# A change to a kernel

A Trainium2 kernel in Tile for eight cores. Each change is traced through the code before it is run; then its result is given, and at the end why.

## The inputs

From the reference program:

~~~python
kernel_name = 'mk_adaln_ffn_d2_seqx_r8_6ee376'
~~~

The reference program's inputs, by name, type and shape, before any split over the cores:

~~~text
x: bfloat16 [32, 128, 128]
fside_BxS_0: bfloat16 [32, 128]
cond_1024: bfloat16 [32, 128]
L0_cond_coeffs: bfloat16 [3, 3, 3]
L0_ffn_Wg: bfloat16 [128, 8]
L0_ffn_bg: bfloat16 [8]
L0_ffn_W1: bfloat16 [8, 128, 256]
L0_ffn_b1: bfloat16 [8, 256]
L0_ffn_W2: bfloat16 [8, 256, 128]
L0_ffn_b2: bfloat16 [8, 128]
L1_cond_Wx: bfloat16 [128, 128]
L1_cond_Wh: bfloat16 [128, 128]
L1_cond_b: bfloat16 [128]
L1_ffn_ln_scale: bfloat16 [128]
L1_ffn_ln_bias: bfloat16 [128]
L1_ffn_gate_w: bfloat16 [8, 128]
L1_ffn_Wg: bfloat16 [8, 128, 256]
L1_ffn_Wu: bfloat16 [8, 128, 256]
L1_ffn_Wd: bfloat16 [8, 256, 128]
L1_ffn_sWg: bfloat16 [128, 256]
L1_ffn_sWu: bfloat16 [128, 256]
L1_ffn_sWd: bfloat16 [256, 128]
~~~

## The kernel

This version passes the check below. Parts that the changes do not touch are left out, as marked.

~~~python
# ... lines 1 to 6 stand in the diff
AF = mybir.ActivationFunctionType
OP = mybir.AluOpType
AX = mybir.AxisListType
E = 8
D = 128
NB = 32
# ... lines 13 to 19 stand in the diff
        "x": (b, None, None),
        "fside_BxS_0": (b, None),
        "cond_1024": (b, None),
    }
def _bc(ap, n):
    return ap.unsqueeze(len(ap.shape)).to_broadcast(list(ap.shape) + [n])
def _top2_gates(nc, pool, pre, lg, inv_t, eps, gt, w):
    v = nc.vector
    t3 = lambda n: pool.tile([128, 2, E], F32, name=pre + n)
    t2 = lambda n: pool.tile([128, 2], F32, name=pre + n)
    z, s2, rd = t2("z"), t2("s2"), t2("rd")
    mx, d, th, sel, den, ex, es = (t3(n) for n in "mx d th sel den ex es".split())
    for r in range(2):
        v.max(out=mx[:, r, :], in_=lg[:, r, :])
    yield
    w.tensor_tensor(d[:], lg, _bc(mx[:, :, 0], E), OP.subtract)
    yield
    v.tensor_tensor(sel[:], lg, _bc(mx[:, :, 1], E), OP.is_ge)
    yield
    nc.scalar.activation(th[:], d[:], AF.Tanh, scale=0.5 * inv_t)
    yield
    v.tensor_scalar(den[:], th[:], -1.0, 1.0, OP.mult, OP.add)
    yield
    v.reciprocal(den[:], den[:])
    w.tensor_scalar(ex[:], th[:], 1.0, None, OP.add)
    yield
    w.tensor_tensor(ex[:], ex[:], den[:], OP.mult)
    yield
    w.tensor_tensor(es[:], ex[:], sel[:], OP.mult)
    yield
    v.tensor_reduce(z[:], ex[:], AX.X, OP.add)
    v.tensor_reduce(s2[:], es[:], AX.X, OP.add)
    yield
    v.scalar_tensor_tensor(rd[:], z[:], float(eps), s2[:], OP.mult, OP.add)
    yield
    v.reciprocal(rd[:], rd[:])
    yield
    w.tensor_tensor(gt, es[:], _bc(rd[:], E), OP.mult)
    yield
def kernel(tc, ins, outs):
    nc = tc.nc
    out = outs[0]
    v, s, pe, g = nc.vector, nc.scalar, nc.tensor, nc.gpsimd
    const_np = np.zeros((128, 152), ml_dtypes.bfloat16)
    const_np[:, :128] = np.eye(128)
    mask_np = np.zeros((128, 12), np.float32)
    for n in range(4):
# ... lines 67 to 74 left out
    with tc.sbuf_pool(name="const", bufs=1) as cp, tc.sbuf_pool(name="work", bufs=1) as wp, \
            tc.sbuf_pool(name="rot", bufs=3) as rp, tc.psum_pool(name="ps", bufs=1) as pp:
        def bank(i, shape=(128, 512), dt=F32, name="bk"):
            return pp.tile(list(shape), dt, name=name, tag=f"k{i}", bufs=1)
        s.preload_act_table(AF.Gelu)
# ... lines 80 to 82 left out
        CT = cp.tile([128, 152], BF, name="CT")
        nc.scalar.dma_start(out=CT[:], in_=const_d[:])
        nc.sync.dma_start(out=FC[0][:], in_=f[:, :].unsqueeze(1).to_broadcast([4, 9, 128]))
        I = CT[:, 0:128]
# ... lines 87 to 91 left out
        X = [cp.tile([128, 2, D], BF, name=f"X{h}") for h in range(2)]
        xv_ = [ins["x"][2 * h:2 * h + 2, :, :].flatten().rearrange("(p r d) -> p r d", p=128, r=2) for h in range(2)]
        Wx = cp.tile([128, 128], BF, name="Wx")
        Wh = cp.tile([128, 128], BF, name="Wh")
        nc.scalar.dma_start(out=X[0][:], in_=xv_[0])
# ... lines 97 to 101 left out
        bgp = cp.tile([128, 2, E], BF, name="bgp")
        v.memset(bgp[:], 0.0)
        nc.gpsimd.dma_start(out=bpad[0:1, :], in_=ins["L1_cond_b"][:].unsqueeze(0))
        nc.gpsimd.dma_start(out=X[1][:], in_=xv_[1])
        W1 = cp.tile([128, E, 256], BF, name="W1")
        W2 = cp.tile([128, E, 2, D], BF, name="W2")
# ... lines 108 to 110 left out
        b2r = cp.tile([8, D], BF, name="b2r")
        nc.sync.dma_start(out=Wh[:], in_=ins["L1_cond_Wh"][:, :])
# ... lines 113 to 116 left out
        nc.sync.dma_start(out=W2[:, 4:8], in_=w2v[:, 4:8])
        nc.sync.dma_start(out=b2r[:], in_=ins["L0_ffn_b2"][:, :])
        Wg0 = cp.tile([128, E], BF, name="Wg0")
        nc.gpsimd.dma_start(out=Wg0[:], in_=ins["L0_ffn_Wg"][:, :])
        nc.gpsimd.dma_start(out=bgp[0:1, :, :], in_=ins["L0_ffn_bg"][:].unsqueeze(0).to_broadcast([2, E]).unsqueeze(0))
        hc4 = cp.tile([4, 128], BF, name="hc4")
        nc.gpsimd.dma_start(out=hc4[:], in_=c[:, :])
        gwr = cp.tile([8, 128], BF, name="gwr")
        nc.gpsimd.dma_start(out=gwr[:], in_=ins["L1_ffn_gate_w"][:, :])
        lnr = cp.tile([2, 128], BF, name="lnr")
        nc.gpsimd.dma_start(out=lnr[0:1, :], in_=ins["L1_ffn_ln_scale"][:].unsqueeze(0))
        nc.gpsimd.dma_start(out=lnr[1:2, :], in_=ins["L1_ffn_ln_bias"][:].unsqueeze(0))
        Wg = cp.tile([128, 9, 256], BF, name="Wg")
        Wu = cp.tile([128, 9, 256], BF, name="Wu")
        Wd = cp.tile([128, 9, 2, D], BF, name="Wd")
        nc.gpsimd.dma_start(out=Wg[:, 8, :], in_=ins["L1_ffn_sWg"][:, :])
        nc.gpsimd.dma_start(out=Wu[:, 8, :], in_=ins["L1_ffn_sWu"][:, :])
        nc.gpsimd.dma_start(out=Wd[:, 8], in_=ins["L1_ffn_sWd"][:, :].rearrange("(p c) d -> p c d", c=2))
        nc.gpsimd.dma_start(out=Wg[:, 0:8, :], in_=ins["L1_ffn_Wg"][:, :, :].rearrange("e d h -> d e h"))
        nc.gpsimd.dma_start(out=Wu[:, 0:8, :], in_=ins["L1_ffn_Wu"][:, :, :].rearrange("e d h -> d e h"))
        nc.gpsimd.dma_start(out=Wd[:, 0:8], in_=ins["L1_ffn_Wd"][:, :, :].rearrange("e (p c) d -> p e c d", c=2))
        e0 = cp.tile([128, 128], BF, name="e0")
        v.memset(e0[:], 0.0)
        v.memset(e0[0:1, :], 1.0)
        ones16 = cp.tile([128, 256], BF, name="ones16")
        v.memset(ones16[:], 1.0)
        one1 = cp.tile([128, 1], F32, name="one1")
        v.memset(one1[:], 1.0 / 128)
        mh = cp.tile([128, 2], F32, name="mh")
        g.memset(mh[:], -0.5)
        m128 = cp.tile([128, 128], F32, name="m128")
        g.memset(m128[:], 1.0 / 128)
        F36 = cp.tile([36, 3, 128], BF, name="F36")
        G36 = cp.tile([36, 2, 256], BF, name="G36")
        b1T = cp.tile([128, 2, 8], F32, name="b1T")
        h0T = cp.tile([128, 4], FP16, name="h0T")
        class Half:
            pass
        a, b = Half(), Half()
        for h, z in enumerate((a, b)):
            z.h = h
            z.xT = cp.tile([128, 256], BF, name=f"xT{h}")
            z.dW = cp.tile([128, 256], BF, name=f"dW{h}")
            z.gt0 = cp.tile([128, 2, E], F32, name=f"gtA{h}")
            z.gt1 = cp.tile([128, 2, E], F32, name=f"gtB{h}")
            z.yT = cp.tile([128, 256], BF, name=f"yT{h}")
            z.xp = cp.tile([128, 256], FP16, name=f"xp{h}")
# ... lines 164 to 170 stand in the diff
            wz = bank(k, name="wz")
            for _ in range(n):
                pe.matmul(wz[:], dz[:, 0:128], dz[:], start=True, stop=True)
        def powers():
            s.activation(y1[0][:], FC[0][:], AF.Identity, scale=mk[:, 0:1], bias=mk[:, 1:2])
            s.activation(y2[0][:], FC[0][:], AF.Identity, scale=mk[:, 2:3], bias=mk[:, 3:4])
            v.tensor_scalar(y1[1][:], FC[1][:], mk[:, 4:5], mk[:, 5:6], OP.mult, OP.add)
            v.tensor_scalar(y2[1][:], FC[1][:], mk[:, 6:7], mk[:, 7:8], OP.mult, OP.add)
            gtab(0)
            gtab(1)
            for i in (2, 1, 0):
                v.scalar_tensor_tensor(F36[:, i, :], y1[0][:], cf[:, i:i + 1], y2[0][:], OP.mult, OP.mult)
        def gtab(n):
            gv = G36[:, n // 2].rearrange("p (c n q) -> p n c q", c=2, n=2)[:, n % 2]
            v.scalar_tensor_tensor(gv, y1[1][:].rearrange("p (q c) -> p c q", c=2), mk[:, 8 + n:9 + n],
                                   y2[1][:].rearrange("p (q c) -> p c q", c=2), OP.mult, OP.mult)
        def transp(z):
            wps = bank((1, 4)[z.h], (128, 256), BF, name="wps")
            for r in range(2):
                pe.transpose(wps[:, r * 128:(r + 1) * 128], X[z.h][:, r, :], I)
            s.copy(z.xT[:], wps[:])
        def cond(z):
            h = z.h
            P01 = bank(6, (128, 2, 256), name="P01")
            P2 = bank(5, (128, 256), name="P2")
            for i in (2, 1, 0):
                pe.matmul(P2[:] if i == 2 else P01[:, i, :], F36[:, i, :], G36[:, h, :], start=True, stop=True)
            yield
            ta = wp.tile([128, 256], F32, name=f"ta{h}")
            v.tensor_tensor(ta[:], z.xT[:], P2[:], OP.mult)
            yield
            v.tensor_tensor(ta[:], ta[:], P01[:, 1, :], OP.add)
            yield
            v.tensor_tensor(ta[:], ta[:], z.xT[:], OP.mult)
            yield
            v.tensor_tensor(z.dW[:], ta[:], P01[:, 0, :], OP.add)
# ... lines 207 to 213 stand in the diff
                pe.matmul(lp[:, r, :], z.dW[:, r * 128:(r + 1) * 128], Wg0[:], start=False, stop=r == 1,
                          skip_group_check=True)
            lg = wp.tile([128, 2, E], F32, name=f"lg{h}")
            v.tensor_copy(lg[:], lp[:])
            yield
            yield from _top2_gates(nc, wp, f"a{h}", lg[:], 1.0 / 5.0, 1e-9, z.gt0[:], v)
            z.gb = wp.tile([128, 2, E], BF, name=f"gb0{h}")
# ... lines 221 to 245 stand in the diff
                for cc in range(2):
                    pe.matmul(dst[:, r, :], hh[:, cc, r * 128:(r + 1) * 128], W2[:, e, cc, :],
                              start=cc == 0, stop=cc == 1)
        def prod0(z, e):
            n = 1 if e >= 6 else 2
            z.pr[e] = rp.tile([128, n, 2, D], BF, name="pr", tag="pr")
            gv_ = z.gt0[:, :, e:e + n].rearrange("p r e -> p e r")
            src = z.oe.pop(e)[:]
            v.tensor_tensor(z.pr[e][:], src.unsqueeze(1) if n == 1 else src, _bc(gv_, D), OP.mult)
        def accum0(z, e):
            if z.yp is None:
                z.yp = bank(7, (128, 256), name="yp")
            pr = z.pr.pop(e)
            for k in range(1 if e >= 6 else 2):
                for r in range(2):
# ... lines 261 to 277 stand in the diff
                    prod0(z, 6)
                    accum0(z, 2)
                yield
                gelu0(z, e, 1)
# ... lines 282 to 289 stand in the diff
                yield
        def tail0(z):
            accum0(z, 4)
            yield
# ... lines 294 to 304 stand in the diff
            yield
            xp = bank(6 if z.h == 0 else 1, (128, 256), name="xp")
            pe.matmul(xp[:], Wx[:], z.xT[:], start=True, stop=False)
            pe.matmul(xp[:], bpad[:], ones16[:], start=False, stop=False)
            pe.matmul(xp[:], Wx[:], z.yT[:], start=False, stop=True)
            v.tensor_scalar(z.xp[:], xp[:], 60000.0, -60000.0, OP.min, OP.max)
            yield
        def classes(ap):
            return ap.rearrange("p (c n q ch) -> p ch c n q", c=2, n=2, ch=2)
        def sweep_bank(z, stop, k):
            ps = bank(k, (128, 8, 2, NB), name="step")
            xv = classes(z.xT[:])
            for ch in range(2):
                pe.matmul(ps[:, 2 * ch:2 * ch + 2], Wx[:], xv[:, ch], start=ch == 0, stop=False, skip_group_check=True)
            pe.matmul(ps[:, 0:4], bpad[:], ones16[:], start=False, stop=stop, skip_group_check=True)
            return ps
        def cls(ap, k):
            return ap.rearrange("p (c n q ch) -> p c ch n q", c=2, n=2, ch=2)[:, k % 2, k // 2]
        def steps(z, ps, prev, last, end, mid=None):
            for k in range(4):
                if prev is not None:
                    pe.matmul(ps[:, k], Wh[:], prev, start=False, stop=True, skip_group_check=True)
                if last:
                    dst = cls(z.H[:], k)
                elif k == 3:
                    dst = end[:, :, 1:1 + NB]
# ... lines 331 to 411 stand in the diff
                    hi, lo = fg[:, 0, :], fg[:, 1, :]
                    sv = sa[:].rearrange("p r d -> p (r d)")
                    v.tensor_copy(hi, sv)
                    v.tensor_tensor(lo, sv, hi, OP.subtract)
# ... lines 416 to 426 stand in the diff
            gw = cp.tile([128, 8], F32, name="gw")
            v.tensor_copy(gw[:], gwp)
            ln = cp.tile([128, 2], F32, name="ln")
            v.tensor_copy(ln[:], lnp)
            gs = cp.tile([128, 8], F32, name="gs")
            v.tensor_scalar(gs[:], gw[:], ln[:, 0:1], None, OP.mult)
# ... lines 433 to 441 stand in the diff
            v.tensor_copy(Rt[:, 0:8], gc[:])
            v.tensor_tensor(Rt[:, 9:17], gc[:], Rt[:, 0:8], OP.subtract)
            v.memset(Rt[:, 8:9], 1.0 / 128)
            v.tensor_copy(cb[:], cb_p)
# ... lines 446 to 457 stand in the diff
                pe.matmul(rl[:, r, 0:8], z.H[:, cs], Rt[:, 9:17], start=False, stop=False, skip_group_check=True)
# ... lines 459 to 465 stand in the diff
            w.tensor_tensor(var[:], rs[:, :, 9], var[:], OP.subtract)
            yield
            w.tensor_scalar(var[:], var[:], 1e-5, None, OP.add)
            yield
            g.tensor_tensor(var[:], var[:], mh[:], OP.pow)
            yield
            lg = wp.tile([128, 2, E], F32, name=f"lgb{h}")
            w.tensor_tensor(lg[:], rs[:, :, 0:8], _bc(var[:], E), OP.mult)
# ... lines 474 to 584 stand in the diff
            with tc.collective(replica_groups=[list(range(8))], shared_outs=[every[:]], sems=1) as cc_:
                (recv,) = cc_.sems
                cc_.remote_dma_broadcast_einops(every[:], z.mine[:].rearrange("p r d -> p (r d)"), remote_sem=recv,
                                                repeat="R p f -> S p R f")
                cc_.wait_inc(recv, 16, acquire=[every[:]])
            ov = out[:, :, :].rearrange("(R h n) t d -> h R (n t d)", R=8, h=2)[h].rearrange("R (p f) -> p R f", p=128)
            nc.sync.dma_start(out=ov, in_=every[:])
        def step(gen, n=1):
            ok = True
            for _ in range(n):
                ok = next(gen, 0) is None
            return ok
        def drain(*gens):
            gens = list(gens)
            while gens:
                gens = [q for q in gens if step(q)]
        ET = mybir.EngineType
        with tc.manual_schedule(engines={ET.PE, ET.Activation, ET.DVE}):
            warm(8)
            powers()
            transp(a)
            ca, cb_, ga, gb = cond(a), cond(b), guess(a), guess(b)
            step(ca)
            step(ga)
            transp(b)
            step(ca)
            warm(1)
            gtab(2)
            step(ga)
            step(gb)
            step(ca)
            b1p = bank(1, (128, 2, 8), name="b1p")
            for cc in range(2):
                pe.matmul(b1p[:, cc, :], b1r[:, cc::2], I[0:8, 0:8], start=True, stop=True)
            warm(1)
            step(ga)
            step(gb)
            step(ca)
            warm(1)
            drain(ca)
            v.tensor_copy(b1T[:], b1p[:])
# ... lines 626 to 632 stand in the diff
            step(l0a, 1)
            step(gb)
            gtab(3)
            step(rt, 2)
            h0p = bank(4, (128, 4), name="h0p")
            pe.matmul(h0p[:], hc4[:], I[0:4, 0:4], start=True, stop=True)
            v.tensor_scalar(h0T[:], h0p[:], 60000.0, -60000.0, OP.min, OP.max)
            for z in (a, b):
                for i in range(2):
                    g.tensor_copy(z.ends[i][:, :, 0:1], h0T[:, 2 * z.h:2 * z.h + 2].unsqueeze(2))
            step(l0a, 1)
            step(cb_)
            step(rt, 1)
            step(cb_)
            step(l0a, 1)
            step(rt, 3)
            step(cb_)
            step(rt, 2)
            step(l0a, 1)
            step(cb_)
            drain(rt)
            drain(cb_)
            rtb = router0(b)
# ... lines 656 to 727 stand in the diff
~~~

## The check

Each version is built for the chip and then run in the instruction-level simulator with its race detector on. The run must end, and the outputs must be finite and agree with the reference within bounds. A version can fail by a data race, a semaphore race, a deadlock, NaN or inf, wrong values, a read of memory that it has not written, or a refusal by the build. The simulator fills memory that was never written with NaN and refuses most reads of bytes that still belong to an earlier tile. Tile gives a tile its slot at its first write; tiles of one tag take their slots in the order in which the code first writes them, while other ready work may be reordered; a deadlock over slots is found when the kernel is built.

## Change 1, to the kernel above

~~~diff
--- before.py
+++ after.py
@@ -1,6 +1,6 @@
 import numpy as np
 import ml_dtypes
-from concourse import mybir
+from concourse import bass, mybir
 F32 = mybir.dt.float32
 BF = mybir.dt.bfloat16
 FP16 = mybir.dt.float16
@@ -13,7 +13,7 @@
 W = 2 * NB
 SWEEPS = 5
 TOL = 2.0 ** -9
-POOL_E = (4, 5)
+POOL_I = ((), (4, 6))
 def input_shard_spec():
     b = ("core_a", "core_b", "hbm")
     return {
@@ -164,7 +164,7 @@
             z.H = cp.tile([128, 256], FP16, name=f"H{h}")
             z.ends = [cp.tile([128, 2, NB + 1], FP16, name=f"end{h}{i}") for i in range(2)]
             z.mine = cp.tile([128, 2, D], BF, name=f"mine{h}")
-            z.oes = {}
+            z.yp, z.u, z.hh, z.oe, z.pr = None, {}, {}, {}, {}
         y1 = [wp.tile([36, 128], BF, name=f"y1{i}") for i in range(2)]
         y2 = [wp.tile([36, 128], BF, name=f"y2{i}") for i in range(2)]
         def warm(n, k=0):
@@ -207,7 +207,7 @@
             yield
         def router0(z):
             h = z.h
-            lp = bank(7, (128, 2, E), name="lp")
+            lp = bank((7, 6)[z.h], (128, 2, E), name="lp")
             pe.matmul(lp[:].rearrange("p r e -> p (r e)"), e0[:], bgp[:].rearrange("p r e -> p (r e)"), start=True,
                       stop=False, skip_group_check=True)
             for r in range(2):
@@ -221,25 +221,25 @@
             v.tensor_copy(z.gb[:], z.gt0[:])
             yield
         def gates_t(z):
-            gTp = bank(5 if z.h == 0 else 2, (8, 256), name="gTp")
+            gTp = bank((5, 6)[z.h], (8, 256), name="gTp")
             for r in range(2):
                 pe.matmul(gTp[:, r * 128:(r + 1) * 128], z.gb[:, r, :], I, start=True, stop=True)
             z.gT = wp.tile([8, 256], BF, name=f"gT{z.h}")
             v.tensor_copy(z.gT[:], gTp[:])
         def up0(z, e):
             z.u[e] = bank(e % 2, (128, 2, 256), name="u")
-            z.hh[e] = rp.tile([128, 2, 256], BF, name="h0", tag="h0")
+            z.hh[e] = rp.tile([128, 2, 256], BF, name="h0", tag="h0", bufs=5)
             for cc in range(2):
                 pe.matmul(z.u[e][:, cc, :], W1[:, e, cc::2], z.dW[:], start=True, stop=True)
         def gelu0(z, e, cc):
             s.activation(z.hh[e][:, cc, :], z.u[e][:, cc, :], AF.Gelu, bias=b1T[:, cc, e:e + 1])
         def down0(z, e):
             if e >= 6:
-                z.oe[e] = bank(((3, 4), (4, 0))[z.h][e - 6], (128, 2, D), name="oe")
+                z.oe[e] = bank(((3, 4), (2, 3))[z.h][e - 6], (128, 2, D), name="oe")
                 dst = z.oe[e]
             else:
                 if e % 2 == 0:
-                    z.oe[e] = bank(((3, 4, 2), (3, 4, 3))[z.h][e // 2], (128, 2, 2, D), name="oe")
+                    z.oe[e] = bank(((3, 4, 2), (2, 3, 4))[z.h][e // 2], (128, 2, 2, D), name="oe")
                 dst = z.oe[e - e % 2][:, e % 2]
             hh = z.hh.pop(e)
             for r in range(2):
@@ -261,17 +261,16 @@
                     pe.matmul(z.yp[:, r * 128:(r + 1) * 128], pr[:, k, r, :], I, start=e + k + r == 0, stop=False,
                               skip_group_check=True)
         def experts0(z):
-            z.yp, z.u, z.hh, z.oe, z.pr = None, {}, {}, {}, {}
             up0(z, 0)
             yield
-            prods = ({3: (0,), 4: (2,), 6: (4,)}, {4: (0,), 5: (2,), 6: (4,)})[z.h]
             for e in range(E):
                 gelu0(z, e, 0)
                 if e + 1 < E:
                     up0(z, e + 1)
-                if e == (6, 7)[z.h]:
+                else:
+                    up0(b, 0)
+                if e == 6:
                     gates_t(z)
-                if e == 6:
                     accum0(z, 0)
                 if e == 7:
                     down0(z, 6)
@@ -282,8 +281,8 @@
                 z.u.pop(e)
                 if 0 < e < 7:
                     down0(z, e - 1)
-                for p in prods.get(e, ()):
-                    prod0(z, p)
+                if e in (3, 4, 6):
+                    prod0(z, {3: 0, 4: 2, 6: 4}[e])
                 if e == 7:
                     down0(z, 7)
                     prod0(z, 7)
@@ -294,11 +293,12 @@
             pe.matmul(z.yp[:], b2r[:], z.gT[:], start=False, stop=False, skip_group_check=True)
             accum0(z, 6)
             yield
+            z.ps = sweep_bank(z, False, 5 + z.h)
+            yield
             accum0(z, 7)
             yv, pv = classes(z.yT[:]), classes(z.yp[:])
             for ch in range(2):
                 v.tensor_copy(yv[:, ch], pv[:, ch])
-            z.ps = sweep_bank(z, False, 5 if z.h == 0 else 2)
             yield
             for ch in range(2):
                 pe.matmul(z.ps[:, 2 * ch:2 * ch + 2], Wx[:], yv[:, ch], start=False, stop=False, skip_group_check=True)
@@ -331,81 +331,80 @@
                 else:
                     st = rp.tile([128, 2, NB], FP16, name="st", tag=f"st{z.h}")
                     dst = st[:]
+                if k == 3 and mid:
+                    mid()
                 s.activation(dst, ps[:, k], AF.Tanh)
                 prev = dst
-                if k == 2 and mid:
-                    mid()
                 yield
         def guess(z):
             yield from steps(z, sweep_bank(z, True, 2 + z.h), None, False, z.ends[1])
-        def fill(z, k):
-            ps = bank(k, (128, 8, 2, NB), name="step")
+        def fill(z, ps):
             xv = classes(z.xp[:])
             for ch in range(2):
                 pe.matmul(ps[:, 2 * ch:2 * ch + 2], I, xv[:, ch], start=ch == 0, stop=False, skip_group_check=True)
-            return ps
         def rnn(z):
-            def mid():
-                z.nps = fill(z, (6, 5)[w % 2])
             for w in range(SWEEPS):
-                yield from steps(z, z.ps, z.ends[(w + 1) % 2][:, :, 0:NB], w == SWEEPS - 1, z.ends[w % 2],
-                                 mid if w < SWEEPS - 1 else None)
-                z.ps = z.nps
+                h0, h1 = (slice(4 * q, 4 * q + 4) for q in (w % 2, 1 - w % 2))
+                yield from steps(z, z.ps[:, h0], z.ends[(w + 1) % 2][:, :, 0:NB], w == SWEEPS - 1, z.ends[w % 2],
+                                 (lambda: fill(z, z.ps[:, h1])) if w < SWEEPS - 1 else None)
         def verify(zs):
             d = wp.tile([128, 2, 2, NB - 1], F32, name="vd")
+            cn = wp.tile([128, 2], F32, name="vc")
             for z in zs:
                 v.tensor_tensor(d[:, z.h], cls(z.H[:], 3)[:, :, 0:NB - 1], z.ends[SWEEPS % 2][:, :, 1:NB], OP.subtract)
+                v.tensor_reduce(cn[:, z.h:z.h + 1], d[:, z.h].rearrange("p n q -> p (n q)"), AX.X, OP.max,
+                                apply_absolute_value=True)
+                v.tensor_scalar(cn[:, z.h:z.h + 1], cn[:, z.h:z.h + 1], TOL, None, OP.is_le)
                 yield
-            cn = wp.tile([128, 1], F32, name="vc")
-            v.tensor_reduce(cn[:], d[:].rearrange("p h n q -> p (h n q)"), AX.X, OP.max, apply_absolute_value=True)
-            v.tensor_scalar(cn[:], cn[:], TOL, None, OP.is_le)
-            yield
-            vp = bank(7, (1, 1), name="vp")
-            pe.matmul(vp[:], cn[:], m128[:, 0:1], start=True, stop=True)
+            vp = b.rl[0:1, 20:21]
+            for z in zs:
+                pe.matmul(vp, cn[:, z.h:z.h + 1], m128[:, 0:1], start=False, stop=z.h == 1, skip_group_check=True)
             bad = wp.tile([1, 1], mybir.dt.int32, name="bad")
-            v.tensor_scalar(bad[:], vp[:], 1.0, None, OP.is_lt)
+            v.tensor_scalar(bad[:], vp, 2.0, None, OP.is_lt)
             a.flag = nc.values_load(bad[:], skip_runtime_bounds_check_because="only compared with 0")
             yield
-        def redo(zs):
+        def redo(zs, k):
+            wg, wu = (t[:].rearrange("p e (j c) -> p c e j", c=2) for t in (Wg, Wu))
+            flat = lambda ap: ap.rearrange("p a j -> p (a j)")
             with tc.If(a.flag != 0):
                 for z in zs:
                     st = z.ends[SWEEPS % 2]
                     with tc.For_i(0, NB, 1):
-                        ps = fill(z, 7)
+                        ps = bank(k, (128, 8, 2, NB), name="step")
+                        fill(z, ps)
                         prev = st[:, :, 0:NB]
-                        for k in range(4):
-                            pe.matmul(ps[:, k], Wh[:], prev, start=False, stop=True, skip_group_check=True)
-                            prev = cls(z.H[:], k)
-                            s.activation(prev, ps[:, k], AF.Tanh)
+                        for q in range(4):
+                            pe.matmul(ps[:, q], Wh[:], prev, start=False, stop=True, skip_group_check=True)
+                            prev = cls(z.H[:], q)
+                            s.activation(prev, ps[:, q], AF.Tanh)
                         v.tensor_copy(st[:, :, 1:1 + NB], prev)
-                    drain(router1(z, 7, v))
+                    fgt = wp.tile([128, 2, 9], F32, name=f"fw{z.h}")
+                    drain(router1(z, k, v, fgt[:, :, 0:E], "f"))
+                    v.memset(fgt[:, :, E:E + 1], 1.0 - z.h)
                     sa = wp.tile([128, 2, D], F32, name=f"fa{z.h}")
-                    yb = bank(7, (128, 2, D), name="fy")
+                    yb = bank(k, (128, 2, D), name="fy")
                     for r in range(2):
                         pe.matmul(yb[:, r, :], z.yT[:, r * 128:(r + 1) * 128], I, start=True, stop=True)
                     v.tensor_copy(sa[:], yb[:])
                     fg = wp.tile([128, 2, 256], BF, name=f"fg{z.h}")
                     ft = wp.tile([128, 2, 256], BF, name=f"ft{z.h}")
-                    for e in range(9 - z.h):
-                        gp = bank(7, (128, 2, 256), name="fgp")
+                    with tc.For_i(0, 9, 1) as e:
+                        gp = bank(k, (128, 2, 256), name="fgp")
                         for cc in range(2):
-                            pe.matmul(gp[:, cc, :], Wg[:, e, cc::2], z.H[:], start=True, stop=True)
+                            pe.matmul(gp[:, cc, :], flat(wg[:, cc, bass.ds(e, 1), :]), z.H[:], start=True, stop=True)
                         s.activation(fg[:], gp[:], AF.Silu)
-                        up = bank(7, (128, 2, 256), name="fup")
+                        up = bank(k, (128, 2, 256), name="fup")
                         for cc in range(2):
-                            pe.matmul(up[:, cc, :], Wu[:, e, cc::2], z.H[:], start=True, stop=True)
+                            pe.matmul(up[:, cc, :], flat(wu[:, cc, bass.ds(e, 1), :]), z.H[:], start=True, stop=True)
                         v.tensor_tensor(ft[:], fg[:], up[:], OP.mult)
-                        po = bank(7, (128, 2, D), name="fo")
+                        po = bank(k, (128, 2, D), name="fo")
                         for r in range(2):
                             for cc in range(2):
-                                pe.matmul(po[:, r, :], ft[:, cc, r * 128:(r + 1) * 128], Wd[:, e, cc, :],
-                                          start=cc == 0, stop=cc == 1)
+                                pe.matmul(po[:, r, :], ft[:, cc, r * 128:(r + 1) * 128],
+                                          flat(Wd[:, bass.ds(e, 1), cc, :]), start=cc == 0, stop=cc == 1)
                         for r in range(2):
-                            if e == 8:
-                                v.tensor_tensor(sa[:, r, :], sa[:, r, :], po[:, r, :], OP.add)
-                            else:
-                                v.scalar_tensor_tensor(sa[:, r, :], po[:, r, :], z.gt1[:, r, e:e + 1], sa[:, r, :],
-                                                       OP.mult, OP.add)
+                            v.scalar_tensor_tensor(sa[:, r, :], po[:, r, :], fgt[:, r, bass.ds(e, 1)], sa[:, r, :],
+                                                   OP.mult, OP.add)
                     if z.h == 0:
                         v.tensor_tensor(z.mine[:], sa[:], X[0][:], OP.add)
                         continue
@@ -416,11 +415,9 @@
                     accf = z.acc[:].rearrange("p r d -> p (r d)")
                     pe.matmul(accf, I, hi, start=True, stop=False, skip_group_check=True)
                     pe.matmul(accf, I, lo, start=False, stop=False, skip_group_check=True)
-                    v.memset(z.gt1[:], 0.0)
-                    for p in z.pend:
-                        v.memset(p[:], 0.0)
+                    v.memset(Wd[:, 0:E], 0.0)
         def consts1():
-            cps = bank(2, name="cps")
+            cps = bank(0, name="cps")
             gwp, lnp = cps[:, 0:8], cps[:, 8:10]
             pe.matmul(gwp, gwr[:], I[0:8, 0:8], start=True, stop=True)
             pe.matmul(lnp, lnr[:], I[0:2, 0:2], start=True, stop=True)
@@ -433,9 +430,10 @@
             lnb = cp.tile([128, 128], F32, name="lnb")
             v.tensor_copy(lnb[:], ln[:, 1:2].to_broadcast([128, 128]))
             yield
-            cps = bank(3, name="cps")
+            cps = bank(4, name="cps")
             mean_p, cb_p = cps[:, 16:24], cps[:, 24:32]
             pe.matmul(mean_p, m128[:], gs[:], start=True, stop=True)
+            yield
             pe.matmul(cb_p, lnb[:], gw[:], start=True, stop=True)
             gc = cp.tile([128, 8], F32, name="gc")
             v.tensor_tensor(gc[:], gs[:], mean_p, OP.subtract)
@@ -446,12 +444,13 @@
             yield
         Rt = cp.tile([128, 17], BF, name="Rt")
         cb = cp.tile([128, 8], F32, name="cb")
-        def router1(z, k, w):
-            h = z.h
+        def router1(z, k, w, gt, pre=""):
+            h = f"{pre}{z.h}"
             hsq = wp.tile([128, 256], F32, name=f"hsq{h}")
             v.tensor_tensor(hsq[:], z.H[:], z.H[:], OP.mult)
             yield
-            rl = bank(k, (128, 2, 10), name="rl")
+            bk = z.rl = bank(k, (128, 32), name="rl")
+            rl = bk[:, 0:20].rearrange("p (r x) -> p r x", r=2)
             for r in range(2):
                 cs = slice(r * 128, (r + 1) * 128)
                 pe.matmul(rl[:, r, 0:9], z.H[:, cs], Rt[:, 0:9], start=r == 0, stop=False, skip_group_check=True)
@@ -459,7 +458,7 @@
                 pe.matmul(rl[:, r, 9:10], hsq[:, cs], one1[:], start=False, stop=r == 1, skip_group_check=True)
             yield
             rs = wp.tile([128, 2, 10], F32, name=f"rs{h}")
-            s.copy(rs[:], rl[:])
+            s.copy(rs[:], rl)
             var = wp.tile([128, 2], F32, name=f"var{h}")
             w.tensor_tensor(var[:], rs[:, :, 8], rs[:, :, 8], OP.mult)
             yield
@@ -474,111 +473,59 @@
             yield
             w.tensor_tensor(lg[:], lg[:], cb[:].unsqueeze(1).to_broadcast([128, 2, E]), OP.add)
             yield
-            yield from _top2_gates(nc, wp, f"b{h}", lg[:], 1.0, 1e-5, z.gt1[:], g)
-        ORDERS = [[8] + list(range(8)), list(range(8)) + [8]]
-        def g1(z, i):
-            z.gp[i] = bank(((0, 2), (5, 0))[z.h][i % 2], (128, 2, 256), name="gp")
-            for cc in range(2):
-                pe.matmul(z.gp[i][:, cc, :], Wg[:, ORDERS[z.h][i], cc::2], z.H[:], start=True, stop=True)
-        def u1(z, i):
-            z.up[i] = bank((1, 3)[(i + z.h) % 2], (128, 2, 256), name="up")
-            for cc in range(2):
-                pe.matmul(z.up[i][:, cc, :], Wu[:, ORDERS[z.h][i], cc::2], z.H[:], start=True, stop=True)
-        def experts1(z, rt):
-            nxt = lambda n: [next(rt, None) for _ in range(n)]
-            oe, ts, wait, pend = None, {}, [], []
-            z.pend = pend
-            z.gp, z.up, z.acc = {}, {}, None
-            ORDER = ORDERS[z.h]
-            n = len(ORDER)
-            def acc():
-                if z.acc is None:
-                    z.acc = bank(7 if z.h == 0 else 6, (128, 2, D), name="acc")
-                    for r in range(2):
-                        pe.matmul(z.acc[:, r, :], z.yT[:, r * 128:(r + 1) * 128], I, start=r == 0, stop=False,
-                                  skip_group_check=True)
-                return z.acc
-            def accum(last=False):
-                p = pend.pop(0)
-                accf = acc()[:].rearrange("p r d -> p (r d)")
-                for k in range(2):
-                    pe.matmul(accf, I, p[:, k].rearrange("p r d -> p (r d)"), start=False, stop=last and k == 1,
+            yield from _top2_gates(nc, wp, f"b{h}", lg[:], 1.0, 1e-5, gt, w)
+        class L1:
+            def __init__(self, z):
+                self.z, h = z, z.h
+                self.order = ([8] + list(range(8)), list(range(8)) + [8])[h]
+                self.gb, self.ub = ((0, 2), (2, 0))[h], ((1, 3), (3, 1))[h]
+                self.gp, self.up, self.sg, self.t, self.oe = {}, {}, {}, {}, {}
+                z.pend, z.acc = {}, None
+            def G(self, i):
+                p = self.gp[i] = bank(self.gb[i % 2], (128, 2, 256), name="gp")
+                for cc in range(2):
+                    pe.matmul(p[:, cc, :], Wg[:, self.order[i], cc::2], self.z.H[:], start=True, stop=True)
+            def U(self, i):
+                p = self.up[i] = bank(self.ub[i % 2], (128, 2, 256), name="up")
+                for cc in range(2):
+                    pe.matmul(p[:, cc, :], Wu[:, self.order[i], cc::2], self.z.H[:], start=True, stop=True)
+            def S(self, i):
+                self.sg[i] = rp.tile([128, 2, 256], BF, name="sg", tag="sg")
+                s.activation(self.sg[i][:], self.gp.pop(i)[:], AF.Silu)
+            def T(self, i):
+                t = self.t[i] = rp.tile([128, 2, 256], BF, name="t1", tag="t1", bufs=4)
+                if i in POOL_I[self.z.h]:
+                    us = rp.tile([128, 2, 256], BF, name="us", tag="us")
+                    s.copy(us[:], self.up.pop(i)[:])
+                    g.tensor_tensor(t[:], self.sg.pop(i)[:], us[:], OP.mult)
+                else:
+                    v.tensor_tensor(t[:], self.sg.pop(i)[:], self.up.pop(i)[:], OP.mult)
+            def acc(self):
+                z = self.z
+                z.acc = bank(7 - z.h, (128, 2, D), name="acc")
+                for r in range(2):
+                    pe.matmul(z.acc[:, r, :], z.yT[:, r * 128:(r + 1) * 128], I, start=r == 0, stop=False,
                               skip_group_check=True)
-            def prods():
-                while wait:
-                    pe_, po = wait.pop(0)
-                    p = rp.tile([128, 2, 2, D], BF, name="pr1", tag="pr")
-                    gv_ = z.gt1[:, :, pe_ - 1:pe_ + 1].rearrange("p r e -> p e r")
-                    v.tensor_tensor(p[:], po[:], _bc(gv_, D), OP.mult)
-                    pend.append(p)
-            def down(j):
-                nonlocal oe
-                e, t = ORDER[j], ts.pop(j)
-                if e == 8:
-                    for r in range(2):
-                        for cc in range(2):
-                            pe.matmul(acc()[:, r, :], t[:, cc, r * 128:(r + 1) * 128], Wd[:, e, cc, :],
-                                      start=False, stop=j == n - 1 and r + cc == 2, skip_group_check=True)
-                    return
-                if e % 2 == 0:
-                    oe = bank(4 if z.h == 0 else (2, 4)[e // 2 % 2], (128, 2, 2, D), name="oe1")
+            def D(self, i):
+                e, t = self.order[i], self.t.pop(i)
+                if e < 8 and e % 2 == 0:
+                    self.oe[e // 2] = bank(4 + e // 2 % 2, (128, 2, 2, D), name="oe1")
                 for r in range(2):
                     for cc in range(2):
-                        pe.matmul(oe[:, e % 2, r, :], t[:, cc, r * 128:(r + 1) * 128], Wd[:, e, cc, :],
-                                  start=cc == 0, stop=cc == 1)
-                if e % 2 == 1:
-                    wait.append((e, oe))
-            done = 0
-            g1(z, 0)
-            yield
-            u1(z, 0)
-            if z.h:
-                acc()
-            yield
-            for i in range(n):
-                e = ORDER[i]
-                sg = rp.tile([128, 2, 256], BF, name="sg", tag="sg")
-                ts[i] = rp.tile([128, 2, 256], BF, name="t1", tag="t1", bufs=4)
-                s.activation(sg[:], z.gp.pop(i)[:], AF.Silu)
-                if i + 1 < n:
-                    g1(z, i + 1)
-                nxt(0 if z.h else 1)
-                yield
-                if e in POOL_E:
-                    us = rp.tile([128, 2, 256], BF, name="us", tag="us")
-                    s.copy(us[:], z.up.pop(i)[:])
-                    g.tensor_tensor(ts[i][:], sg[:], us[:], OP.mult)
-                else:
-                    v.tensor_tensor(ts[i][:], sg[:], z.up.pop(i)[:], OP.mult)
-                if i + 1 < n:
-                    u1(z, i + 1)
-                if pend:
-                    accum()
-                lag = 2 if z.h == 0 or (i and ORDER[i - 1] in POOL_E) else 1
-                while done <= i - lag:
-                    down(done)
-                    done += 1
-                nxt(0 if z.h else 20 if i == 4 else 1)
-                if i >= 4:
-                    prods()
-                yield
-            if ORDER[-1] == 8:
-                prods()
-                while pend:
-                    accum()
-                while done < n:
-                    down(done)
-                    done += 1
-            else:
-                while done < n:
-                    down(done)
-                    done += 1
-                prods()
-                yield
-                while pend:
-                    accum(len(pend) == 1)
-            v.tensor_tensor(z.mine[:], z.acc[:], X[z.h][:], OP.add)
-            yield
+                        dst = self.z.acc[:, r, :] if e == 8 else self.oe[e // 2][:, e % 2, r, :]
+                        pe.matmul(dst, t[:, cc, r * 128:(r + 1) * 128], Wd[:, e, cc, :], start=e < 8 and cc == 0,
+                                  stop=e < 8 and cc == 1, skip_group_check=e == 8)
+            def P(self, k):
+                p = self.z.pend[k] = rp.tile([128, 2, 2, D], BF, name="pr1", tag="pr")
+                gv_ = self.z.gt1[:, :, 2 * k:2 * k + 2].rearrange("p r e -> p e r")
+                v.tensor_tensor(p[:], self.oe.pop(k)[:], _bc(gv_, D), OP.mult)
+            def A(self, k):
+                p = self.z.pend.pop(k)
+                for q in range(2):
+                    pe.matmul(self.z.acc[:].rearrange("p r d -> p (r d)"), I, p[:, q].rearrange("p r d -> p (r d)"),
+                              start=False, stop=k == 3 and q == 1, skip_group_check=True)
+            def fin(self):
+                v.tensor_tensor(self.z.mine[:], self.z.acc[:], X[self.z.h][:], OP.add)
         def ship(z):
             h = z.h
             every = cp.tile([128, 8, 256], BF, name=f"every{h}")
@@ -626,7 +573,7 @@
             step(ga)
             step(gb)
             warm(1)
-            l0a, l0b = experts0(a), experts0(b)
+            l0a = experts0(a)
             rt = router0(a)
             step(l0a, 1)
             step(rt, 1)
@@ -656,72 +603,140 @@
             cs = consts1()
             while 7 not in a.u:
                 step(l0a)
-            step(l0a)
-            step(l0b, 1)
-            drain(l0a)
+                step(rtb, 2)
+            drain(rtb)
+            step(l0a, 3)
+            gates_t(b)
             ta, tb = tail0(a), tail0(b)
             ra, rb = rnn(a), rnn(b)
+            def gl(e):
+                gelu0(b, e, 0)
+                gelu0(b, e, 1)
+                b.u.pop(e)
+            up0(b, 1)
+            gl(0)
             step(ta)
-            step(l0b, 1)
-            step(ta, 2)
-            step(l0b, 1)
+            up0(b, 2)
+            step(ta)
+            gl(1)
+            step(ta)
+            step(ta)
+            up0(b, 3)
+            down0(b, 0)
+            gl(2)
+            down0(b, 1)
+            gl(3)
             step(ta)
             step(ra)
-            step(l0b, 1)
+            up0(b, 4)
             step(ta)
-            n = 0
-            while step(l0b):
+            work = {
+                (4, 0): (lambda: down0(b, 2), lambda: prod0(b, 0)),
+                (4, 1): (lambda: up0(b, 5),),
+                (5, 0): (lambda: down0(b, 3), lambda: prod0(b, 2)),
+                (5, 1): (lambda: up0(b, 6),),
+                (6, 0): (lambda: down0(b, 4),),
+                (6, 1): (lambda: up0(b, 7), lambda: accum0(b, 0)),
+                (7, 0): (lambda: down0(b, 5), lambda: prod0(b, 4)),
+                (7, 1): (lambda: down0(b, 6), lambda: prod0(b, 6), lambda: accum0(b, 2)),
+            }
+            for e, cc in work:
+                gelu0(b, e, cc)
                 step(ra)
-                if n in (0, 1, 2, 3):
-                    step(rtb, 4)
-                if n == 6:
-                    step(cs)
-                n += 1
-            drain(rtb)
+                for w in work[e, cc]:
+                    w()
+            s.preload_act_table(AF.Silu)
+            down0(b, 7)
+            prod0(b, 7)
+            step(ra)
+            step(tb, 2)
+            step(ra)
             step(tb)
             step(ra)
-            step(tb, 2)
+            step(tb)
+            step(ra)
+            step(cs)
             step(ra)
             step(tb)
             step(rb)
             step(ra)
             step(tb)
-            for _ in range(2):
+            step(cs)
+            step(rb)
+            step(ra)
+            step(cs)
+            while step(ra):
                 step(rb)
                 warm(1, 4)
-                step(ra)
-                warm(1, 4)
-            step(cs)
-            while step(ra):
-                warm(1, 4)
-                step(rb)
-                warm(1, 4)
-            ra_, rb_ = router1(a, 7, v), router1(b, 6, g)
-            l1a, l1b = experts1(a, ra_), experts1(b, rb_)
-            s.preload_act_table(AF.Silu)
+            vf, ra_, rb_ = verify((a, b)), router1(a, 7, g, a.gt1[:]), router1(b, 6, g, b.gt1[:])
+            la, lb = L1(a), L1(b)
+            step(ra_)
+            la.G(0)
+            la.U(0)
+            step(ra_)
             step(rb)
             step(ra_, 1)
-            step(l1a, 1)
-            warm(1, 4)
-            step(ra_, 1)
-            step(l1a, 1)
-            step(ra_, 4)
-            while step(rb):
-                step(l1a)
-            vf = verify((a, b))
-            step(l1a)
+            la.S(0)
+            la.G(1)
+            la.acc()
+            n = 0
+            more = True
+            while n < 18:
+                i, odd = divmod(n, 2)
+                if n:
+                    more = step(rb)
+                    if not odd:
+                        la.S(i)
+                        if i < 8:
+                            la.G(i + 1)
+                        la.D(i - 1)
+                if odd:
+                    la.T(i)
+                    if i < 8:
+                        la.U(i + 1)
+                if n in (9, 13, 17):
+                    la.P(n // 4 - 2)
+                if n in (12, 16):
+                    la.A(n // 4 - 3)
+                if n < 11:
+                    step(ra_, 2)
+                else:
+                    drain(ra_)
+                n += 1
+            drain(rb)
+            step(rb_)
+            la.D(8)
+            la.P(3)
+            lb.G(0)
+            lb.U(0)
+            la.A(2)
             step(vf, 2)
-            step(rb_, 2)
-            step(l1a)
+            step(rb_)
             step(vf)
-            while step(l1a):
-                step(rb_)
-            drain(vf)
-            step(l1b, 2)
-            while step(rb_):
-                pass
-            step(l1b, 2)
-            redo((a, b))
+            step(rb_)
+            lb.acc()
+            la.A(3)
+            la.fin()
+            redo((a, b), 7)
             ship(a)
-            drain(l1b)
+            for i in range(9):
+                lb.S(i)
+                if i < 8:
+                    lb.G(i + 1)
+                if i:
+                    lb.D(i - 1)
+                step(rb_, 3)
+                lb.T(i)
+                if i < 8:
+                    lb.U(i + 1)
+                if i == 3:
+                    drain(rb_)
+                    lb.P(0)
+                if i in (4, 6, 8):
+                    lb.P(i // 2 - 1)
+                if i in (4, 6, 8):
+                    lb.A(i // 2 - 2)
+            lb.D(8)
+            lb.A(3)
+            lb.fin()
             ship(b)
~~~

### Trace

1. Hunks in order.
 - Import: adds `bass`, used as `bass.ds`.
 - `POOL_I`: indexed by half and slot; only half b, slots 4 and 6, goes to Pool.
 - `Half`: `z.yp, z.u, z.hh, z.oe, z.pr` are initialised early.
 - `router0`: `lp` of b moves to bank 6. `gates_t`: b moves to bank 6.
 - `up0`: tag `h0` gets 5 slots. `down0`: b uses banks 2, 3, 4, then 2, 3.
 - `experts0`: serves a only, and issues `up0(b, 0)` at e=7.
 - `tail0`: `sweep_bank` becomes its own step, banks 5 and 6.
 - `steps`/`fill`/`rnn`: `mid` runs after the k=3 matmul; two halves of one bank replace two banks.
 - `verify`: its result sits in column 20 of `b.rl`.
 - `redo`: bank k, a `For_i` over 9 experts with `bass.ds(e, 1)`, and `fgt` weights; it zeroes `Wd[:, 0:E]`.
 - `consts1`: banks 0 and 4, one more yield. `router1`: 32-column `rl`, gate destination passed in.
 - `L1` replaces `experts1`. The main sequence is rewritten.

2. New names. `class L1` has a method `D`, while its methods use `D` as a size, as in `bank(7 - z.h, (128, 2, D))`. Does the method hide the size? Class scope is not visible inside method bodies, so `D` is the module's 128. `fill`'s closure over `h1` is called inside the same `w` trip, so its late binding is harmless.

3. Half-bank sweeps. `ps` is (128, 8, 2, 32), 512 fp32 columns, one bank. At w=0, `h0` is 0:4 and `h1` is 4:8. After the k=3 matmul, `mid` fills 4:8 with `start=ch == 0`, which clears the has_written bits of the whole bank. Does that damage 0:4? The Trainium skill's PSUM page says `first_mm` clears bits, not data, and 0:4 gets no further matmul before its k=3 tanh.
 The fill's ch=1 matmul finds clear bits and overwrites; the `Wh` matmuls then find set bits and add. At w=1 the roles swap: fill of 0:4 comes after the last matmul on 4:8, and stale bits of 0:4 are cleared by that same start. At w=4 no fill is issued. `last` writes `z.H`. Numerically sound; PE writes and ACT reads of this one tile are ordered by Tile's bank tracking.

4. Is `z.xp` written before the first fill? `tail0` steps are: 1 accum 4, 2 bias and accum 6, 3 `sweep_bank`, 4 accum 7 and `yT`, 5 `Wx` matmul, 6 `xp`. For a, five steps precede the first `step(ra)`, and the sixth follows it, before the `work` loop. The fill comes at the fourth `step(ra)`. For b, steps 1 to 5 precede the first `step(rb)` and step 6 precedes the second. Closed.

5. Layer-0 banks for b.
 - `up0(b, 0)` takes bank 0 after `gelu0(a, 6, 1)`.
 - `up0(b, 1)` takes bank 1 after a's e=7.
 - Each later `up0` follows the second gelu of expert e-2; `up0(b, 7)` at (6,1) follows expert 5.
 - `oe`: b0 bank 2 follows `prod0(a, 4)`; b2 bank 3 follows `prod0(a, 6)`; b4 bank 4 follows `prod0(a, 7)`; b6 bank 2 follows `prod0(b, 0)`; b7 bank 3 follows `prod0(b, 2)`.
 - `yp` of b in bank 7 at (6,1) follows a's copy to `yT`.
 - Bank 6 sees `P01`, `lp`, `gTp`, a's `xp`, b's `ps`, each after the reader of the one before.

6. Slots of `pr` (3). Written: a0, a2, a4, a6, a7, b0, b2, b4, b6, b7, then `pr1`. b0 needs accum a4 (ta step 1); b2 needs a6 (step 2); b4 needs a7 (step 4); b6 needs `accum0(b, 0)` at (6,1); b7 needs `accum0(b, 2)` at (7,1). All precede. `h0` holds at most three or four live tiles of 5: gl(0), gl(1), then a down before gl(2). Two extra slots cost 2 KiB.

7. `L1` for a: slots are [8, 0..7]. n=2: S(1), G(2) into bank 0 after S(0), D(0). n=3: T(1), U(2) into bank 1 after T(0).
 n=9: `la.P(n // 4 - 2)` gives P(0); D(0..3) are issued, so experts 0 and 1 are complete. D(5) opens expert 4 in bank 4 at n=12, after P(0). D(7) opens expert 6 in bank 5 at n=16, after P(1) at n=13. n=17: P(2), with D(6) at n=14. P(3) follows D(8).
 Does P(0) read `a.gt1` before it is written? `router1` has 8 yields and the gates 12, so the write is step 20. Three steps come earlier; trips 0 to 8 add 18, making 21. The write is in trip 8, before trip 9. Closed by one trip.

8. `L1` for b: S, G, D(i-1), T, U. P(0) at i=3 follows `drain(rb_)` and D(2). P(1), P(2), P(3) at i=4, 6, 8 follow D(3), D(5), D(7). Bank 4 reopens for expert 4 at i=5, bank 5 for expert 6 at i=7. `pr1` slots: b's P(0) needs a's A(1); P(3) needs b's A(0), at i=4. Pool slots 4 and 6: `s.copy(us[:], ...)` moves `up` to SBUF, so Pool touches no PSUM. The handover banks 2 and 3 (`lb.G(0)`, `lb.U(0)`) were last read by a's S(7) and T(7).

9. `verify`. `vp = b.rl[0:1, 20:21]` needs `b.rl`: the first `step(rb_)` makes `hsq`, the second the `rl` matmuls, and the third `step(vf)` follows. Column 20 was never written; does `start=False` add to garbage? `rl`'s r=0 matmul has start=True over 128 partitions, so the column's bit is clear: the first `vp` matmul overwrites, the second adds. Sums of 1/128 are exact, 1.0 per half, compared with 2.0. `lb.acc()` in bank 6 follows both the read of `vp` and `s.copy(rs[:], rl)`.

10. Bank 7: b's `yp` is read by tb step 4; a's `rl` is copied before `la.acc()`; `la.fin()` reads `acc` before `redo(..., 7)`. No slot wait points forward. `consts1` holds bank 4 from its second step to its third, with no other bank-4 tile between; `warm(1, 4)` comes after. The second start there clears bits only; `mean_p` data stays.

11. `redo`. `flat(wg[:, cc, bass.ds(e, 1), :])` is [128, 128] with free step 2, the same bytes as `Wg[:, e, cc::2]`. `Wd` flattens to [128, 128]. `fgt[:, r, bass.ds(e, 1)]` is [128, 1] fp32: column 8 is 1 for a and 0 for b. Whether the builder takes a register-held offset in the scalar operand is not shown; nothing printed forbids it. Partitions come from dim 0 throughout.
 For b, zeroed `Wd[:, 0:E]` makes the later products 0, while expert 8 stays and is computed after `redo` from the new `H`. `fg` and `ft` are first written in the loop, in pools with their own tags, so nothing competes for the slots.

12. Weighing: no definite fault was met. The riskiest new accesses are the shared-bank fill, closed by the bits-not-data rule with the k=3 matmul already issued, and P(0) of a, closed by step 20 falling in trip 8. The residual risk is the builder's view of the dynamic slices in `redo`. The forecast is a pass.

Verdict before the run: it passes the check (chance of passing: 77 in 100).

### Result

The version passed the check.

## Why change 1 passed

A near version deadlocked:

~~~text
concourse.bass_interp.DeadlockException: Deadlock detected!
Tile rs1_1151 (needed by I-1011, BassTileConditionalBlock from kernel.py::369) is waiting for a slot of tag 'rs1' (without tag= or offset=, a tile's tag is its name) of pool 'work' (bufs=1); all of that tag's slots are held by rs1_1000.
If the tiles on a line above must be live at the same time, raise bufs= for their tag or give some of them another tag.
Core 0, ins I-1232, InstRemoteDMABroadcastHostgenTriggerAnt from kernel.py::536 deadlocked waiting for instruction I-1117, InstTensorTensor from kernel.py::410 to complete in instruction I-1232
[cut]
~~~

From that version to this one (the hunks that bear on the fault; 4 others are left out):

~~~diff
--- before.py
+++ after.py
@@ -379,7 +379,6 @@
                             s.activation(prev, ps[:, q], AF.Tanh)
                         v.tensor_copy(st[:, :, 1:1 + NB], prev)
-                    drain(router1(z, k, v))
                     fgt = wp.tile([128, 2, 9], F32, name=f"fw{z.h}")
-                    v.tensor_copy(fgt[:, :, 0:E], z.gt1[:])
+                    drain(router1(z, k, v, fgt[:, :, 0:E], "f"))
                     v.memset(fgt[:, :, E:E + 1], 1.0 - z.h)
                     sa = wp.tile([128, 2, D], F32, name=f"fa{z.h}")
@@ -417,7 +416,5 @@
                     pe.matmul(accf, I, hi, start=True, stop=False, skip_group_check=True)
                     pe.matmul(accf, I, lo, start=False, stop=False, skip_group_check=True)
-                    v.memset(z.gt1[:], 0.0)
-                    for p in z.pend.values():
-                        v.memset(p[:], 0.0)
+                    v.memset(Wd[:, 0:E], 0.0)
         def consts1():
             cps = bank(0, name="cps")
@@ -448,10 +445,11 @@
         Rt = cp.tile([128, 17], BF, name="Rt")
         cb = cp.tile([128, 8], F32, name="cb")
-        def router1(z, k, w):
-            h = z.h
+        def router1(z, k, w, gt, pre=""):
+            h = f"{pre}{z.h}"
             hsq = wp.tile([128, 256], F32, name=f"hsq{h}")
             v.tensor_tensor(hsq[:], z.H[:], z.H[:], OP.mult)
             yield
-            rl = bank(k, (128, 2, 10), name="rl")
+            bk = z.rl = bank(k, (128, 32), name="rl")
+            rl = bk[:, 0:20].rearrange("p (r x) -> p r x", r=2)
             for r in range(2):
                 cs = slice(r * 128, (r + 1) * 128)
@@ -476,5 +474,5 @@
             w.tensor_tensor(lg[:], lg[:], cb[:].unsqueeze(1).to_broadcast([128, 2, E]), OP.add)
             yield
-            yield from _top2_gates(nc, wp, f"b{h}", lg[:], 1.0, 1e-5, z.gt1[:], w)
+            yield from _top2_gates(nc, wp, f"b{h}", lg[:], 1.0, 1e-5, gt, w)
         class L1:
             def __init__(self, z):
@@ -697,8 +695,8 @@
                     if i < 8:
                         la.U(i + 1)
-                if n in (8, 12, 16):
+                if n in (9, 13, 17):
                     la.P(n // 4 - 2)
-                if n in (11, 15):
-                    la.A((n - 11) // 4)
+                if n in (12, 16):
+                    la.A(n // 4 - 3)
                 if n < 11:
                     step(ra_, 2)
~~~

The easiest place to break is `redo`, which calls `router1` for b while b's ordinary `router1` is unfinished. Before `redo((a, b), 7)` three `step(rb_)` calls run, so `rs1` is written. Its later reader, `w.tensor_tensor(lg[:], rs[:, :, 0:8], ...)`, is emitted after the block, by `step(rb_, 3)` in b's loop.

The deciding rule is in the message: a tile's tag is its name, and `work` has `bufs=1`. The near version called `drain(router1(z, k, v))` with `h = z.h`, so the conditional block needed a second `rs1` (`rs1_1151`) while `rs1_1000` could be released only by a reader after that block. The broadcast I-1232 waiting on I-1117 is likely the consequence.

Here `h = f"{pre}{z.h}"` with `"f"` gives `rsf1`, `hsqf1` and gate names from `bf1`. Half a is safe here: `drain(ra_)` precedes `redo`.

Two more lines matter, by the code (not run). b's gates finish after `redo`, so the old `v.memset(z.gt1[:], 0.0)` would be overwritten and the routed experts counted twice; `v.memset(Wd[:, 0:E], 0.0)` lasts. With the router steps of the sequence printed above, the old `n in (8, 12, 16)` would put `la.P(0)` after 19 of them, before step 20 writes `a.gt1`.

On a chip. No chip run of this version is shown, and a pass in the simulator leaves that open.

The trace in hindsight. The trace never compared the redo router's tags with those of b's open `router1`, which is the danger the near run shows; step 11 cleared only `fg` and `ft`. Step 7 did close another real risk: 8 + 12 yields put the gate write at step 20, in trip 8, before `P(0)` at n=9.

Step 6 is loose, though not false, in "at most three or four live tiles of 5": counted from the first writes, in the order of the code, the most is three, first reached with experts 2, 3 and 4 at `gelu0(b, 4, 0)`.

The result settles step 11's doubt that the build takes `fgt[:, r, bass.ds(e, 1)]`. Whether the redo arm executed is not shown.

To carry over. When a conditional block reuses a generator whose ordinary instance is still half-run, list the tile names both create in a `bufs=1` pool, and check that each earlier tile's last reader comes before the block.
